# A change to a kernel

A Trainium2 kernel in Tile for eight cores. Each change is traced through the code before it is run; then its result is given, and at the end why.

## The inputs

From the reference program:

~~~python
kernel_name = 'mk_early_fusion_d1_tok_img256_r4_fdeaf4'
~~~

The reference program's inputs, by name, type and shape, before any split over the cores:

~~~text
x: bfloat16 [8, 64, 128, 64]
txt: bfloat16 [8, 32, 64]
L0_tok_W: bfloat16 [64, 1152]
L0_attn_w_qkv: bfloat16 [192, 64]
L0_attn_w_proj: bfloat16 [64, 64]
L0_attn_b_proj: bfloat16 [64]
L0_ffn_gate_w: bfloat16 [64, 8]
L0_ffn_gate_b: bfloat16 [8]
L0_ffn_W1: bfloat16 [8, 64, 128]
L0_ffn_b1: bfloat16 [8, 128]
L0_ffn_W2: bfloat16 [8, 128, 64]
L0_ffn_b2: bfloat16 [8, 64]
~~~

## The kernel

This version passes the check below. Lines that stand in the diff are not repeated here, as marked.

~~~python
import numpy as np
import concourse.bass as bass
import concourse.tile as tile
from concourse import mybir
F32 = mybir.dt.float32
F16 = mybir.dt.float16
BF16 = mybir.dt.bfloat16
I32 = mybir.dt.int32
ALU = mybir.AluOpType
ACTF = mybir.ActivationFunctionType
# ... lines 11 to 16 stand in the diff
def kernel(tc, ins, outs):
    nc = tc.nc
    x, txt = ins["x"], ins["txt"]
    out = outs[0]
    p = np.arange(16)[None, :]
    f = np.arange(9)[:, None]
    ang = 2 * np.pi * f * p / 16
    dft_np = np.concatenate([np.cos(ang) / 4, -np.sin(ang) / 4], 0).astype(np.float16)
# ... lines 25 to 30 stand in the diff
    c_const = nc.inline_tensor(const_np, name="c_const")
    with (
        tc.sbuf_pool(name="const", bufs=1) as cp,
        tc.sbuf_pool(name="work", bufs=2) as wk,
        tc.sbuf_pool(name="pp", bufs=4) as ppool,
        tc.psum_pool(name="ps", bufs=2) as ps,
        tc.psum_pool(name="pm", bufs=3) as pm,
        tc.psum_pool(name="po", bufs=1) as po,
        tc.manual_schedule(engines={ENG.PE, ENG.Activation, ENG.DVE, ENG.SP}),
    ):
        eps = cp.tile([128, 1], F32, name="eps")
        nc.vector.memset(eps[:], 1e-5)
        warm = cp.tile([128, 1], F32, name="warm")
        nc.scalar.activation(warm[:], eps[:], ACTF.Sqrt)
        dft = cp.tile([18, 16], F16, name="dft")
        nc.sync.dma_start(out=dft[:], in_=c_dft[:, :])
        wf = cp.tile([18, 64, 64], BF16, name="wf")
        nc.sync.dma_start(out=wf[:], in_=ins["L0_tok_W"][:, :].rearrange("d (r c) -> r d c", r=18))
# ... lines 49 to 55 stand in the diff
        nc.gpsimd.dma_start(out=wqkv[:], in_=ins["L0_attn_w_qkv"][:, :].rearrange("(s r) c -> r s c", s=3))
        tx = cp.tile([32, 64], BF16, name="tx")
        nc.gpsimd.dma_start(out=tx[:], in_=txt[0])
        xs = cp.tile([128, 17, 4, 64], BF16, name="xs")
        xv = x[0].rearrange("c (n h j) v -> h c n (j v)", n=16, h=2, j=4)
        xsf = xs[:].rearrange("p n j v -> p n (j v)")
# ... lines 62 to 78 stand in the diff
        nc.sync.dma_start(out=b2[:], in_=ins["L0_ffn_b2"][:, :])
        wqT = cp.tile([64, 4, 32], BF16, name="wqT")
        wkT = cp.tile([64, 4, 32], BF16, name="wkT")
        nc.vector.memset(wqT[:], 0.0)
        nc.vector.memset(wkT[:], 0.0)
        vbd = cp.tile([128, 4, 17], F16, name="vbd")
        nc.vector.memset(vbd[:], 0.0)
        kbd = cp.tile([128, 4, 32], BF16, name="kbd")
        nc.vector.memset(kbd[:], 0.0)
        qbd = cp.tile([128, 4, 32], BF16, name="qbd")
        nc.vector.memset(qbd[:], 0.0)
        nmx = cp.tile([128, 1056], BF16, name="nmx")
        nc.vector.memset(nmx[:], 0.0)
        kone = cp.tile([128, 1], F32, name="kone")
# ... lines 93 to 100 stand in the diff
            nc.gpsimd.memset(vbd[32 * h:32 * h + 32, h, 16:17], 1.0)
        wvT = cp.tile([64, 64], BF16, name="wvT")
# ... lines 103 to 114 stand in the diff
        h_sb = cp.tile([128, 9, 64], F32, name="h_sb")
        h1 = cp.tile([128, 9, 64], F32, name="h1")
        obs = {
            0: cp.tile([128, 5, 64], BF16, name="ob0"),
# ... lines 119 to 125 stand in the diff
            P = src.shape[0]
            st = wk.tile([128, 4, 6], F32, name="st" + tag, tag="st")
            mv = wk.tile([128, 4, 2], F32, name="mv" + tag, tag="mv", bufs=4)
            for i in range(n):
                nc.vector.bn_stats(st[:P, i, :], src[:, i, :])
            for i in range(n):
                nc.vector.bn_aggr(mv[:P, i, :], st[:P, i, :])
            return mv
        def rstd_act(mv, P, n, tag):
            v = wk.tile([128, 4], F32, name="v" + tag, tag="v")
            y = wk.tile([128, 4], F32, name="y" + tag, tag="y", bufs=4)
            nc.scalar.activation(v[:P, :n], mv[:P, :n, 1], ACTF.Sqrt, bias=eps[:P])
            nc.vector.reciprocal(y[:P, :n], v[:P, :n])
            return y
        def rstd_dve(mv, P, n, tag):
            v = wk.tile([128, 4], F32, name="v" + tag, tag="v")
            y = wk.tile([128, 4], F32, name="y" + tag, tag="y", bufs=4)
            t = wk.tile([128, 4], F32, name="t" + tag, tag="t")
            ti = wk.tile([128, 4], I32, name="ti" + tag, tag="ti")
            nc.vector.tensor_scalar(v[:P, :n], mv[:P, :n, 1], 1e-5, None, op0=ALU.add)
            nc.vector.tensor_scalar(ti[:P, :n], v[:P, :n].bitcast(I32), 1, None, op0=ALU.logical_shift_right)
            nc.vector.tensor_scalar(y[:P, :n].bitcast(I32), ti[:P, :n], -1.0, float(0x5F3759DF), op0=ALU.mult, op1=ALU.add)
            for _ in range(2):
                nc.vector.tensor_tensor(t[:P, :n], y[:P, :n], y[:P, :n], op=ALU.mult)
                nc.vector.scalar_tensor_tensor(t[:P, :n], t[:P, :n], -0.5, v[:P, :n], op0=ALU.mult, op1=ALU.mult)
                nc.vector.scalar_tensor_tensor(y[:P, :n], t[:P, :n], 1.5, y[:P, :n], op0=ALU.add, op1=ALU.mult)
            return y
        def apply(src, dst, mv, y, i0, n):
            P = src.shape[0]
            for i in range(n):
                d, sr = dst[:, i], src[:, i, :]
                if len(d.shape) == 3:
                    sr = sr.unsqueeze(1).to_broadcast([P, 2, 64])
                nc.vector.tensor_scalar(d, sr, mv[:P, i0 + i, 0:1], y[:P, i0 + i:i0 + i + 1], op0=ALU.subtract, op1=ALU.mult)
        def transposes(src, n, tag):
            P = src.shape[0]
            tp = misc([64, 512], F16, "tp" + tag)
# ... lines 163 to 183 stand in the diff
        nc.vector.tensor_scalar(wqT[:, :, 1:17], wt[:, 0, :].rearrange("p (h d) -> p h d", h=4), 0.25, None, op0=ALU.mult)
        nc.vector.tensor_copy(wkT[:, :, 1:17], wt[:, 1, :].rearrange("p (h d) -> p h d", h=4))
        wq2 = wqT[:].rearrange("p h d -> p (h d)")
        wk2 = wkT[:].rearrange("p h d -> p (h d)")
        gr = misc([64, 2, 64], F32, "gr")
        for i, w in enumerate((wqT, wkT)):
            wd = cp.tile([64, 64], BF16, name=f"wd{i}")
            nc.gpsimd.tensor_copy(wd[:].rearrange("p (h d) -> p h d", h=4), w[:, :, 1:17])
            nc.tensor.matmul(gr[:, i, :], lhsT=wd[:], rhs=wd[:], start=True, stop=True)
        nc.vector.tensor_copy(wvT[:], wt[:, 2, :])
        nc.vector.tensor_copy(h_sb[0:32, 8, :], tx[:])
# ... lines 195 to 211 stand in the diff
        rs = cp.tile([64, 1], F32, name="rs")
        nc.vector.tensor_reduce(rs[:], gk[:], axis=AX.X, op=ALU.add)
        hself = cp.tile([64, 4], F32, name="hself")
        nc.gpsimd.tensor_copy(hself[:], hsel)
# ... lines 216 to 239 stand in the diff
            kB = cp.tile([128, 1056], BF16, name="kB")
            hc = cp.tile([128, 2, 64], F32, name="hcB")
# ... lines 242 to 248 stand in the diff
                apply(hc[:], hb[:], mv, y, 0, 2)
                tp = transposes(hb[:], 2, f"B{c}")
                nc.vector.tensor_copy(hnB[:, 256 * c:256 * c + 256], tp[:, 0:256])
            nc.vector.tensor_copy(hnB[:, 1024:1056], hnT[:, 1024:1056])
            for lo in (0, 352, 704):
                qk = ps.tile([128, 2, 512], F32, tag="s", name=f"qkB{lo}")
                nc.tensor.matmul(qk[:, 0, 0:352], lhsT=wq2, rhs=hnB[:, lo:lo + 352], start=True, stop=True)
                nc.tensor.matmul(qk[:, 1, 0:352], lhsT=wk2, rhs=hnB[:, lo:lo + 352], start=True, stop=True)
                nc.vector.tensor_copy(qB[:, lo:lo + 352], qk[:, 0, 0:352])
                nc.vector.tensor_copy(kB[:, lo:lo + 352], qk[:, 1, 0:352])
            nm = cp.tile([128, 4, 32], BF16, name="nmB")
            nc.vector.memset(nm[:], 0.0)
            ma = cp.tile([128, 2], F32, name="maB")
            for t in range(9):
                P = 32 if t == 8 else 128
                for h in range(4):
                    r = slice(32 * h, 32 * h + 32)
                    lq = qB[r, 128 * t:128 * t + P]
                    s = ps.tile([128, 2, 512], F32, tag="s", name=f"sB{t}_{h}")
                    for j in range(2):
                        nc.tensor.matmul(s[0:P, j, :], lhsT=lq, rhs=kB[r, 512 * j:512 * j + 512], start=True, stop=True)
                    s2 = misc([128, 32], F32, f"sxB{t}_{h}")
                    nc.tensor.matmul(s2[0:P], lhsT=lq, rhs=kB[r, 1024:1056], start=True, stop=True)
                    nc.vector.tensor_reduce(ma[0:P, 0:1], s[0:P].rearrange("p a b -> p (a b)"), axis=AX.X, op=ALU.max)
                    nc.vector.tensor_reduce(ma[0:P, 1:2], s2[0:P], axis=AX.X, op=ALU.max)
                    nc.vector.tensor_tensor(ma[0:P, 0:1], ma[0:P, 0:1], ma[0:P, 1:2], op=ALU.max)
                    nc.vector.tensor_scalar(nm[0:P, h, 0:1], ma[0:P, 0:1], -1.0, None, op0=ALU.mult)
                nt = misc([128, 128], BF16, f"ntB{t}")
                nc.tensor.transpose(nt[:, 0:P], nm[0:P].rearrange("p h d -> p (h d)"), identb[0:P, 0:P])
# ... lines 278 to 296 stand in the diff
                nc.tensor.matmul(vp[:, t, :], lhsT=hnT[:, 256 * c + 128 * t:256 * c + 128 * t + 128], rhs=wvT[:], start=True, stop=True)
            nc.vector.tensor_copy(va[:, 2 * c:2 * c + 2, :, 0:16], vp[:].rearrange("p t (h d) -> p t h d", h=4))
        kbd2 = kbd[:].rearrange("p h d -> p (h d)")
        qbd2 = qbd[:].rearrange("p h d -> p (h d)")
        def front_text():
            qk_t = misc([128, 128], F32, "qk_t")
            tcols = hnT[:, 1024:1056]
            nc.tensor.matmul(qk_t[:, 0:32], lhsT=wq2, rhs=tcols, start=True, stop=True)
            nc.tensor.matmul(qk_t[:, 32:64], lhsT=wk2, rhs=tcols, start=True, stop=True)
            for h in range(4):
                r = slice(32 * h, 32 * h + 32)
                nc.tensor.matmul(qk_t[r, 64:80], lhsT=tcols, rhs=wvT[:, 16 * h:16 * h + 16], start=True, stop=True)
            for h in range(4):
                r = slice(32 * h, 32 * h + 32)
                nc.vector.tensor_tensor(qbd[r, h, :], qk_t[r, 0:32], nmx[r, 1024:1056], op=ALU.add)
                nc.vector.tensor_scalar(kbd[r, h, :], qk_t[r, 32:64], kone[r], None, op0=ALU.add)
                nc.vector.tensor_copy(vbd[r, h, 0:16], qk_t[r, 64:80])
            wp = misc([64, 64], BF16, "wp")
# ... lines 315 to 333 stand in the diff
        COL = {0: 0, 2: 512, 3: 768, 1: 1024}
        o_ps = {}
        started = set()
        def av(c, idx, lhsT, rhs):
            if c not in o_ps:
                o_ps[c] = po.tile([128, 4, 4, 17], F32, tag="o", name=f"o{c}")
            nc.tensor.matmul(o_ps[c][idx], lhsT=lhsT, rhs=rhs, start=c not in started, stop=False, skip_group_check=True)
            started.add(c)
        class Unit:
            def __init__(self, c, qt, nq, kts, hp):
                self.a = (c, qt, nq, kts, hp)
            def S(self):
# ... lines 346 to 355 stand in the diff
                nc.scalar.activation(self.p[:], self.s[:], ACTF.Exp)
            def AV(self):
                c, qt, nq, kts, hp = self.a
                w = 128 * nq
                for j in range(2):
                    h = 2 * hp + j
                    for ki, kt in enumerate(kts):
                        for t in range(nq):
                            av(c, np.s_[:, qt + t - T0[c], h, :], self.p[:, j, w * ki + 128 * t:w * ki + 128 * t + 128], va[:, kt, h, :])
        class TextKeys:
            def __init__(self, c):
                self.c = c
            def S(self):
                c = self.c
                w = 128 * NT[c]
                self.s = ps.tile([128, 512], F32, tag="s", name=f"sx{c}")
                nc.tensor.matmul(self.s[:, 0:w], lhsT=kbd2, rhs=q_sb[:, COL[c]:COL[c] + w], start=True, stop=True)
            def E(self):
                w = 128 * NT[self.c]
                self.p = ppool.tile([128, 512], BF16, tag="pt", name=f"px{self.c}")
                nc.scalar.activation(self.p[:, 0:w], self.s[:, 0:w], ACTF.Exp)
            def AV(self):
                for t in range(NT[self.c]):
                    av(self.c, np.s_[:, t, :, :], self.p[:, 128 * t:128 * t + 128], vbd[:])
        class TextQueries:
            def S(self):
                self.s = ps.tile([128, 8, 128], F32, tag="s", name="st")
                for kt in range(8):
                    nc.tensor.matmul(self.s[:, kt, :], lhsT=k_sb[:, 128 * kt:128 * kt + 128], rhs=qbd2, start=True, stop=True)
                self.s2 = misc([128, 128], F32, "stt")
                nc.tensor.matmul(self.s2[:], lhsT=kbd2, rhs=qbd2, start=True, stop=True)
            def E(self):
                self.p = ppool.tile([128, 8, 128], BF16, tag="pt", name="ptx")
                nc.scalar.activation(self.p[:], self.s[:], ACTF.Exp)
                self.p2 = ppool.tile([128, 128], BF16, tag="ptt", name="ptt", bufs=1)
                nc.scalar.activation(self.p2[:], self.s2[:], ACTF.Exp)
            def AV(self):
                for h in range(4):
# ... lines 394 to 400 stand in the diff
            rc = wk.tile([128, 16], F32, name=f"rc{c}", tag="rc")
            ov = o[0:P, 0:n].rearrange("p t h d -> p (t h) d")
            nc.vector.reciprocal(rc[0:P, 0:4 * n], ov[:, :, 16])
            on = wk.tile([128, 4, 64], F16, name=f"on{c}", tag="on")
# ... lines 405 to 435 stand in the diff
            z = wk.tile([128, 4, 8], F32, name=f"z{c}", tag="z")
# ... lines 437 to 443 stand in the diff
            nc.vector.tensor_scalar(dn[0:P, 0:n], th[0:P, 0:n], -1.0, 1.0, op0=ALU.mult, op1=ALU.add)
            nc.vector.reciprocal(dn[0:P, 0:n], dn[0:P, 0:n])
            nc.vector.scalar_tensor_tensor(th[0:P, 0:n], th[0:P, 0:n], 1.0, dn[0:P, 0:n], op0=ALU.add, op1=ALU.mult)
            sm = wk.tile([128, 4], F32, name=f"sm{c}", tag="sm")
            nc.vector.tensor_reduce(sm[0:P, 0:n], th[0:P, 0:n], axis=AX.X, op=ALU.add)
            nc.vector.reciprocal(sm[0:P, 0:n], sm[0:P, 0:n])
            nc.vector.tensor_tensor(th[0:P, 0:n], th[0:P, 0:n], mk[0:P, 0:n], op=ALU.mult)
# ... lines 451 to 467 stand in the diff
            def up(self):
                P, c0 = self.P, COL[self.c] + self.P * self.t
                self.s = ps.tile([128, 2, 4, 128], F32, tag="s", name="m" + self.n)
                for e in range(8):
                    j = e % 2
                    nc.tensor.matmul(self.s[:, j, e // 2, 0:P], lhsT=w1c[64 * j:64 * j + 64, e, :], rhs=x2T[64 * j:64 * j + 64, c0:c0 + P], start=True, stop=True)
            def gelu(self):
                P = self.P
                self.hid = wk.tile([128, 2, 4, 128], BF16, name="hid" + self.n, tag="hid", bufs=5)
                nc.scalar.activation(self.hid[:, :, :, 0:P], self.s[:, :, :, 0:P], ACTF.Gelu)
            def down(self):
                P = self.P
                self.y = misc([128, 8, 64], F32, "y" + self.n)
                for e in range(8):
                    nc.tensor.matmul(self.y[0:P, e, :], lhsT=self.hid[:, e % 2, e // 2, 0:P], rhs=w2[:, e, :], start=True, stop=True)
            def scale(self):
# ... lines 484 to 498 stand in the diff
            F = 320 if c == 0 else 64 * n
            every = cp.tile([128, 8, F], BF16, name=f"every{c}")
            with tc.collective(replica_groups=[list(range(8))], shared_outs=[every[:]], sems=1) as cc:
# ... lines 502 to 510 stand in the diff
        for kts in ((0, 1),):
            units += [Unit(0, 0, 2, kts, 0), Unit(0, 0, 2, kts, 1), Unit(0, 2, 2, kts, 0), Unit(0, 2, 2, kts, 1)]
        for kt in range(2, 8):
# ... lines 514 to 537 stand in the diff
        front_v(0)
# ... lines 539 to 599 stand in the diff
~~~

## The check

Each version is built for the chip and then run in the instruction-level simulator with its race detector on. The run must end, and the outputs must be finite and agree with the reference within bounds. A version can fail by a data race, a semaphore race, a deadlock, NaN or inf, wrong values, a read of memory that it has not written, or a refusal by the build. The simulator fills memory that was never written with NaN and refuses most reads of bytes that still belong to an earlier tile. Tile gives a tile its slot at its first write; tiles of one tag take their slots in the order in which the code first writes them, while other ready work may be reordered; a deadlock over slots is found when the kernel is built.

## Change 1, to the kernel above

~~~diff
--- before.py
+++ after.py
@@ -11,6 +11,7 @@
 AX = mybir.AxisListType
 ENG = mybir.EngineType
 SAFE = (74.0 / 64.0) ** 2
+SHIFT = 0.125
 def input_shard_spec():
     m = ("core_a", "core_b", "hbm")
     return {"x": (m, None, None, None), "txt": (m, None, None)}
@@ -25,6 +26,7 @@
     const_np = np.zeros((128, 324), np.float16)
     const_np[:, 0:128] = np.eye(128)
     const_np[0:64, 128:192] = const_np[0:64, 192:256] = np.eye(64) - 1.0 / 64
+    const_np[64, 128:256] = 1.0 / (64 * SHIFT)
     const_np[0:64, 256:320] = np.kron(np.eye(4), np.ones((16, 16)))
     const_np[0:64, 320:324] = np.kron(np.eye(4), np.ones((16, 1)))
     c_dft = nc.inline_tensor(dft_np, name="c_dft")
@@ -49,7 +51,7 @@
         cst = cp.tile([128, 324], F16, name="cst")
         nc.gpsimd.dma_start(out=cst[:], in_=c_const[:, :])
         ident = cst[:, 0:128]
-        cen = cst[0:64, 128:256]
+        cen = cst[0:65, 128:256]
         hmask = cst[0:64, 256:320]
         hsel = cst[0:64, 320:324]
         wqkv = cp.tile([64, 3, 64], BF16, name="wqkv")
@@ -62,17 +64,15 @@
         for lo, hi in ((0, 5), (5, 9), (9, 16)):
             for h in range(2):
                 nc.sync.dma_start(out=xsf[64 * h:64 * h + 64, lo:hi], in_=xv[h][:, lo:hi])
-        w1r = cp.tile([64, 1024], BF16, name="w1r")
-        b1r = cp.tile([1, 1024], BF16, name="b1r")
-        nc.sync.dma_start(out=w1r[:].rearrange("k (e m) -> k e m", e=8), in_=ins["L0_ffn_W1"][:, :, :].rearrange("e k m -> k e m"))
-        nc.sync.dma_start(out=b1r[:].rearrange("k (e m) -> k e m", e=8), in_=ins["L0_ffn_b1"][:, :].unsqueeze(0))
+        w1r = cp.tile([65, 1032], BF16, name="w1r")
+        nc.sync.dma_start(out=w1r[0:64, 0:1024].rearrange("k (e m) -> k e m", e=8), in_=ins["L0_ffn_W1"][:, :, :].rearrange("e k m -> k e m"))
+        nc.sync.dma_start(out=w1r[64:65, 0:1024].rearrange("k (e m) -> k e m", e=8), in_=ins["L0_ffn_b1"][:, :].unsqueeze(0))
+        nc.sync.dma_start(out=w1r[0:64, 1024:1032], in_=ins["L0_ffn_gate_w"][:, :])
+        nc.sync.dma_start(out=w1r[64:65, 1024:1032], in_=ins["L0_ffn_gate_b"][:].unsqueeze(0))
         wpn = cp.tile([64, 64], BF16, name="wpn")
         nc.sync.dma_start(out=wpn[:], in_=ins["L0_attn_w_proj"][:, :])
         wpa = cp.tile([65, 64], BF16, name="wpa")
         nc.sync.dma_start(out=wpa[64:65, :], in_=ins["L0_attn_b_proj"][:].unsqueeze(0))
-        gwa = cp.tile([65, 8], BF16, name="gwa")
-        nc.sync.dma_start(out=gwa[0:64, :], in_=ins["L0_ffn_gate_w"][:, :])
-        nc.sync.dma_start(out=gwa[64:65, :], in_=ins["L0_ffn_gate_b"][:].unsqueeze(0))
         w2 = cp.tile([128, 8, 64], BF16, name="w2")
         nc.sync.dma_start(out=w2[:], in_=ins["L0_ffn_W2"][:, :, :].rearrange("e k m -> k e m"))
         b2 = cp.tile([8, 64], BF16, name="b2")
@@ -93,8 +93,8 @@
         nc.vector.memset(kone[:], 0.0)
         for h in range(4):
             nc.vector.memset(kone[32 * h:32 * h + 1, :], 1.0)
-        on64 = cp.tile([1, 128], BF16, name="on64")
-        nc.gpsimd.memset(on64[:], 1.0 / 64)
+        qm = cp.tile([128, 4, 1024], BF16, name="qm")
+        nc.vector.memset(qm[:], 0.0)
         va = cp.tile([128, 8, 4, 17], F16, name="va")
         nc.gpsimd.memset(va[:, :, :, 16:17], 1.0)
         for h in range(4):
@@ -103,12 +103,10 @@
         for h in range(2):
             nc.gpsimd.tensor_copy(xs[64 * h:64 * h + 64, 16], xs[64:128, 15, 3:4, :].to_broadcast([64, 4, 64]))
         oT = cp.tile([65, 1056], F16, name="oT")
-        nc.gpsimd.memset(oT[64:65, :], 1.0)
-        x2g = cp.tile([65, 1056], F16, name="x2g")
-        nc.gpsimd.memset(x2g[64:65, :], 1.0)
         identb = cp.tile([128, 128], BF16, name="identb")
         x2T = cp.tile([128, 1056], F16, name="x2T")
         w1c = cp.tile([128, 8, 128], F16, name="w1c")
+        gwc = cp.tile([64, 8], F16, name="gwc")
         hnT = cp.tile([64, 1056], F16, name="hnT")
         q_sb = cp.tile([128, 1024], BF16, name="q_sb")
         k_sb = cp.tile([128, 1024], BF16, name="k_sb")
@@ -119,7 +117,6 @@
             2: cp.tile([128, 2, 64], BF16, name="ob2"),
             3: cp.tile([128, 2, 64], BF16, name="ob3"),
         }
-        nc.gpsimd.memset(obs[0][:, 4, :], 0.0)
         def misc(shape, dt, name):
             return pm.tile(shape, dt, tag="m", name=name)
         def stats(src, n, tag):
@@ -163,21 +160,23 @@
             for i in range(n):
                 nc.tensor.transpose(tp[:, i * P:(i + 1) * P], src[:, i, :], ident[0:P, 0:P])
             return tp
-        M = cp.tile([128, 2, 4, 64], F16, name="M")
-        mp = misc([128, 32, 16], F32, "mp")
-        for dd in range(32):
-            nc.tensor.matmul(mp[:, dd, :], lhsT=wf[:, 2 * dd:2 * dd + 2, :].rearrange("r a c -> r (a c)"), rhs=dft[:], start=True, stop=True)
-        mpv = mp[:].rearrange("p d (b h j) -> p h d b j", b=2, h=2, j=4)
-        Mv = M[:].rearrange("p b j (d t) -> p t h d b j" if False else "p b j (d t) -> p t d b j", t=2)
+        M = cp.tile([128, 2, 2, 2, 4, 16], F16, name="M")
+        for g in range(2):
+            mp = misc([128, 16, 16], F32, f"mp{g}")
+            for dd in range(16):
+                d = 32 * g + 2 * dd
+                nc.tensor.matmul(mp[:, dd, :], lhsT=wf[:, d:d + 2, :].rearrange("r a c -> r (a c)"), rhs=dft[:], start=True, stop=True)
+            mpv = mp[:].rearrange("p d (b h j) -> p h b j d", b=2, h=2, j=4)
+            for d2 in range(2):
+                for h in range(2):
+                    src = mpv[64 * d2:64 * d2 + 64, h]
+                    dst = M[64 * h:64 * h + 64, g, d2]
+                    if g == 0:
+                        nc.vector.tensor_copy(dst, src)
+                    else:
+                        nc.scalar.copy(dst, src)
+        Mv = M[:].rearrange("p g t b j d -> p b j g d t")
         nc.vector.tensor_copy(identb[:], ident)
-        for h in range(2):
-            for d2 in range(2):
-                src = mpv[64 * d2:64 * d2 + 64, h]
-                dst = Mv[64 * h:64 * h + 64, d2]
-                if d2 == 0:
-                    nc.vector.tensor_copy(dst, src)
-                else:
-                    nc.scalar.copy(dst, src)
         wt = misc([64, 4, 64], BF16, "wt")
         for s in range(3):
             nc.tensor.transpose(wt[:, s, :], wqkv[:, s, :], identb[0:64, 0:64])
@@ -195,17 +194,17 @@
         mvt = stats(h_sb[0:32, 8:9, :], 1, "t")
         yt = rstd_act(mvt, 32, 1, "t")
         hnt = wk.tile([32, 1, 64], F16, name="hnt", tag="hnt")
-        def tokens(c, hp, i0):
-            for t in range(2):
-                for a in range(2):
-                    k = 0
-                    for b in range(2):
-                        for j in range(4):
-                            nc.tensor.matmul(hp[64 * a:64 * a + 64, i0 + t, :], lhsT=xs[:, 4 * c + 2 * a + t + b, j, :], rhs=M[:, b, j, :], start=(k == 0), stop=(k == 7))
-                            k += 1
+        def tokens(tiles, hp):
+            for t, i in enumerate(tiles):
+                k = 0
+                for b in range(2):
+                    for j in range(4):
+                        for a in range(2):
+                            n = 4 * a + i if i < 4 else 8 + 4 * ((i - 4) // 2) + 2 * a + i % 2
+                            nc.tensor.matmul(hp[64 * a:64 * a + 64, t, :], lhsT=xs[:, n + b, j, :], rhs=Mv[:, b, j], start=(k == 0), stop=(k == 7))
+                        k += 1
         hp01 = misc([128, 4, 64], F32, "hp01")
-        tokens(0, hp01, 0)
-        tokens(1, hp01, 2)
+        tokens(range(4), hp01)
         gk = cp.tile([64, 64], F32, name="gk")
         nc.vector.tensor_tensor(gk[:], gr[:, 1, :], hmask, op=ALU.mult)
         nc.vector.tensor_tensor(gk[:], gr[:, 0, :], gk[:], op=ALU.mult)
@@ -216,24 +215,25 @@
         apply(h_sb[0:32, 8:9, :], hnt[:], mvt, yt, 0, 1)
         fs = misc([1, 4], F32, "fs")
         nc.tensor.matmul(fs[:], lhsT=rs[:], rhs=hself[:], start=True, stop=True)
-        fm = cp.tile([1, 1], F32, name="fm")
-        nc.vector.tensor_reduce(fm[:], fs[:], axis=AX.X, op=ALU.max)
-        flag = cp.tile([1, 1], I32, name="flag")
-        nc.vector.tensor_scalar(flag[:], fm[:], SAFE, None, op0=ALU.is_gt)
-        unsafe = nc.values_load(flag[0:1, 0:1], engines=(ENG.PE, ENG.DVE), min_val=0, max_val=1)
         mv01 = stats(hp01[:], 4, "f01")
         nc.scalar.copy(h_sb[:, 0:4, :], hp01[:])
         y01 = rstd_act(mv01, 128, 4, "f01")
         nc.scalar.activation(warm[:], eps[:], ACTF.Exp)
         hn01 = wk.tile([128, 4, 64], F16, name="hn01", tag="hn")
         apply(hp01[:], hn01[:], mv01, y01, 0, 4)
+        fm = cp.tile([1, 1], F32, name="fm")
+        nc.vector.tensor_reduce(fm[:], fs[:], axis=AX.X, op=ALU.max)
+        flag = cp.tile([1, 1], I32, name="flag")
+        nc.vector.tensor_scalar(flag[:], fm[:], SAFE, None, op0=ALU.is_gt)
+        hp23 = misc([128, 4, 64], F32, "hp23")
+        tokens(range(4, 8), hp23)
         we = ps.tile([128, 2, 512], F32, tag="s", name="we")
         for j in range(2):
-            nc.tensor.matmul(we[:, j, :], lhsT=cen, rhs=w1r[:, 512 * j:512 * j + 512], start=True, stop=False)
-            nc.tensor.matmul(we[:, j, :], lhsT=on64[:], rhs=b1r[:, 512 * j:512 * j + 512], start=False, stop=True)
+            nc.tensor.matmul(we[:, j, :], lhsT=cen, rhs=w1r[:, 512 * j:512 * j + 512], start=True, stop=True)
         nc.scalar.copy(w1c[:].rearrange("p e m -> p (e m)"), we[:].rearrange("p j m -> p (j m)"))
         tpt = transposes(hnt[:], 1, "t")
         nc.vector.tensor_copy(hnT[:, 1024:1056], tpt[:, 0:32])
+        unsafe = nc.values_load(flag[0:1, 0:1], engines=(ENG.PE, ENG.DVE), min_val=0, max_val=1)
         def row_maxima():
             hnB = cp.tile([64, 1056], F16, name="hnB")
             qB = cp.tile([128, 1056], BF16, name="qB")
@@ -242,7 +242,7 @@
             hb = cp.tile([128, 2, 64], F16, name="hbB")
             for c in range(4):
                 hp = misc([128, 2, 64], F32, f"hpB{c}")
-                tokens(c, hp, 0)
+                tokens((2 * c, 2 * c + 1), hp)
                 nc.vector.tensor_copy(hc[:], hp[:])
                 mv = stats(hc[:], 2, f"B{c}")
                 y = rstd_dve(mv, 128, 2, f"B{c}")
@@ -278,19 +278,28 @@
                 nc.vector.tensor_copy(nmx[:, 128 * t:128 * t + P], nt[:, 0:P])
         with tc.If(unsafe > 0):
             row_maxima()
+        nc.gpsimd.memset(oT[64:65, :], 1.0)
+        nc.gpsimd.memset(obs[0][:, 4, :], 0.0)
         def front_T(c, hn):
             tp = transposes(hn, 2, f"f{c}")
             nc.vector.tensor_copy(hnT[:, 256 * c:256 * c + 256], tp[:, 0:256])
-        def front_qk(c, act):
+        def front_qk(c, fast):
             cols = slice(256 * c, 256 * c + 256)
-            qk = misc([128, 2, 256], F32, f"qk{c}")
-            nc.tensor.matmul(qk[:, 0, :], lhsT=wq2, rhs=hnT[:, cols], start=True, stop=True)
-            nc.tensor.matmul(qk[:, 1, :], lhsT=wk2, rhs=hnT[:, cols], start=True, stop=True)
-            if act:
-                nc.scalar.activation(k_sb[:, cols], qk[:, 1, :], ACTF.Identity, bias=kone[:])
-            nc.vector.tensor_tensor(q_sb[:, cols], qk[:, 0, :], nmx[:, cols], op=ALU.add)
-            if not act:
-                nc.vector.tensor_scalar(k_sb[:, cols], qk[:, 1, :], kone[:], None, op0=ALU.add)
+            qp = misc([128, 256], F32, f"qp{c}")
+            nc.tensor.matmul(qp[:], lhsT=wq2, rhs=hnT[:, cols], start=True, stop=True)
+            kp = misc([128, 256], F32, f"kp{c}")
+            nc.tensor.matmul(kp[:], lhsT=wk2, rhs=hnT[:, cols], start=True, stop=True)
+            if fast:
+                nc.scalar.activation(k_sb[:, cols], kp[:], ACTF.Identity, bias=kone[:])
+                for h in range(2):
+                    r = slice(32 * h, 32 * h + 32)
+                    nc.vector.tensor_tensor(qm[r, h, cols], qp[r], nmx[r, cols], op=ALU.add)
+            else:
+                nc.vector.tensor_scalar(k_sb[:, cols], kp[:], kone[:], None, op0=ALU.add)
+            nc.vector.tensor_tensor(q_sb[:, cols], qp[:], nmx[:, cols], op=ALU.add)
+            for h in range(2 if fast else 0, 4):
+                r = slice(32 * h, 32 * h + 32)
+                nc.gpsimd.tensor_copy(qm[r, h, cols], q_sb[r, cols])
         def front_v(c):
             vp = misc([128, 2, 64], F32, f"vp{c}")
             for t in range(2):
@@ -315,19 +324,25 @@
             nc.tensor.transpose(wp[:], wpn[:], identb[0:64, 0:64])
             nc.vector.tensor_copy(wpa[0:64, :], wp[:])
         def gen_front23():
+            nc.vector.tensor_copy(h_sb[:, 4:8, :], hp23[:])
             mv = stats(h_sb[:, 4:8, :], 4, "f23")
-            yield
             y = rstd_dve(mv, 128, 4, "f23")
+            yield 1
             hn = wk.tile([128, 4, 64], F16, name="hn23", tag="hn")
             apply(h_sb[:, 4:8, :], hn[:], mv, y, 0, 4)
-            yield
+            yield 2
             for c in (2, 3):
                 front_T(c, hn[:, 2 * c - 4:2 * c - 2, :])
-                yield
+                yield 1
                 front_qk(c, False)
-                yield
-                front_v(c)
-                yield
+                yield 1
+            front_v(2)
+            front_v(3)
+            yield 1
+            wg = misc([128, 8], F32, "wg")
+            nc.tensor.matmul(wg[:], lhsT=cen, rhs=w1r[:, 1024:1032], start=True, stop=True)
+            nc.vector.tensor_copy(gwc[:], wg[0:64, :])
+            yield 1
             front_text()
         T0 = {0: 0, 2: 4, 3: 6, 1: 8}
         NT = {0: 4, 2: 2, 3: 2, 1: 1}
@@ -346,10 +361,9 @@
                 c, qt, nq, kts, hp = self.a
                 w = 128 * nq
                 self.s = ps.tile([128, 2, 512], F32, tag="s", name=f"s{c}_{qt}_{kts[0]}_{hp}")
-                for j in range(2):
-                    r = slice(64 * hp + 32 * j, 64 * hp + 32 * j + 32)
-                    for ki, kt in enumerate(kts):
-                        nc.tensor.matmul(self.s[:, j, w * ki:w * ki + w], lhsT=k_sb[r, 128 * kt:128 * kt + 128], rhs=q_sb[r, 128 * qt:128 * qt + w], start=True, stop=True)
+                for ki, kt in enumerate(kts):
+                    for j in range(2):
+                        nc.tensor.matmul(self.s[:, j, w * ki:w * ki + w], lhsT=k_sb[:, 128 * kt:128 * kt + 128], rhs=qm[:, 2 * hp + j, 128 * qt:128 * qt + w], start=True, stop=True)
             def E(self):
                 c, qt, nq, kts, hp = self.a
                 self.p = ppool.tile([128, 2, 512], BF16, tag="pt", name=f"p{c}_{qt}_{kts[0]}_{hp}")
@@ -394,7 +408,7 @@
                     for kt in range(8):
                         av(1, np.s_[0:32, 0, h, :], self.p[:, kt, 32 * h:32 * h + 32], va[:, kt, h, :])
                     av(1, np.s_[0:32, 0, h, :], self.p2[:, 32 * h:32 * h + 32], vbd[:, h, :])
-        cws = {}
+        cws, cwTs, cwBs = {}, {}, {}
         def post(c):
             n, P, t0, col = NT[c], (32 if c == 1 else 128), T0[c], COL[c]
             o = o_ps[c]
@@ -405,31 +419,30 @@
             nc.vector.tensor_tensor(
                 on[0:P, 0:n].rearrange("p t (h d) -> p (t h) d", h=4), ov[:, :, 0:16],
                 rc[0:P, 0:4 * n].unsqueeze(2).to_broadcast([P, 4 * n, 16]), op=ALU.mult)
-            yield
+            yield 1
             tp = transposes(on[0:P, 0:n], n, f"o{c}")
             nc.vector.tensor_copy(oT[0:64, col:col + n * P], tp[:, 0:n * P])
-            yield
+            yield 1
             pj = misc([128, 4, 64], F32, f"pj{c}")
             for t in range(n):
                 nc.tensor.matmul(pj[0:P, t, :], lhsT=oT[:, col + P * t:col + P * t + P], rhs=wpa[:], start=True, stop=True)
             h1c = h1[0:P, t0:t0 + n, :]
             nc.vector.tensor_tensor(h1c, pj[0:P, 0:n, :], h_sb[0:P, t0:t0 + n, :], op=ALU.add)
             mv = stats(h1c, n, f"p{c}")
-            yield
+            yield 2
             y = rstd_dve(mv, P, n, f"p{c}")
-            yield
+            yield 2
             xn = wk.tile([128, 4, 2, 64], F16, name=f"xn{c}", tag="xn")
             apply(h1c, xn[0:P, 0:n], mv, y, 0, n)
-            yield
+            yield (2 if n == 4 else 1)
             tx2 = misc([128, 512], F16, f"tx{c}")
             for i in range(n):
                 nc.tensor.transpose(tx2[:, i * P:(i + 1) * P], xn[0:P, i].rearrange("p a d -> p (a d)"), ident[0:P, 0:P])
-            nc.vector.tensor_scalar(x2T[:, col:col + n * P], tx2[:, 0:n * P], 1.0, None, op0=ALU.add)
-            nc.vector.tensor_copy(x2g[0:64, col:col + n * P], tx2[0:64, 0:n * P])
-            yield
+            nc.vector.tensor_scalar(x2T[:, col:col + n * P], tx2[:, 0:n * P], SHIFT, None, op0=ALU.add)
+            yield 1
             g = misc([128, 4, 8], F32, f"g{c}")
             for t in range(n):
-                nc.tensor.matmul(g[0:P, t, :], lhsT=x2g[:, col + P * t:col + P * t + P], rhs=gwa[:], start=True, stop=True)
+                nc.tensor.matmul(g[0:P, t, :], lhsT=x2T[0:64, col + P * t:col + P * t + P], rhs=gwc[:], start=True, stop=True)
             m8 = wk.tile([128, 4, 8], F32, name=f"m8{c}", tag="m8")
             for t in range(n):
                 nc.vector.max(m8[0:P, t, :], g[0:P, t, :])
@@ -437,7 +450,7 @@
             nc.vector.tensor_tensor(z[0:P, 0:n], g[0:P, 0:n], m8[0:P, 0:n, 0:1].to_broadcast([P, n, 8]), op=ALU.subtract)
             mk = wk.tile([128, 4, 8], F32, name=f"mk{c}", tag="mk")
             nc.vector.tensor_tensor(mk[0:P, 0:n], g[0:P, 0:n], m8[0:P, 0:n, 1:2].to_broadcast([P, n, 8]), op=ALU.is_ge)
-            yield
+            yield 1
             th = wk.tile([128, 4, 8], F32, name=f"th{c}", tag="th")
             nc.scalar.activation(th[0:P, 0:n], z[0:P, 0:n], ACTF.Tanh, scale=0.5)
             dn = wk.tile([128, 4, 8], F32, name=f"dn{c}", tag="dn")
@@ -451,17 +464,20 @@
             cw = cp.tile([128, 4, 8], F16, name=f"cw{c}")
             nc.vector.tensor_tensor(cw[0:P, 0:n], th[0:P, 0:n], sm[0:P, 0:n].unsqueeze(2).to_broadcast([P, n, 8]), op=ALU.mult)
             cws[c] = cw
-            yield
+            yield 2
             ct = misc([8, 512], F16, f"ct{c}")
             for t in range(n):
                 nc.tensor.transpose(ct[:, P * t:P * t + P], cw[0:P, t, :], ident[0:P, 0:P])
-            cwT = wk.tile([8, 512], F16, name=f"cwT{c}", tag="cwT")
+            cwT = cp.tile([8, 512], F16, name=f"cwT{c}")
             nc.vector.tensor_copy(cwT[:, 0:n * P], ct[:, 0:n * P])
-            yield
-            bb = misc([128, 4, 64], F32, f"bb{c}")
-            for t in range(n):
-                nc.tensor.matmul(bb[0:P, t, :], lhsT=cwT[:, P * t:P * t + P], rhs=b2[:], start=True, stop=True)
-            nc.vector.tensor_tensor(h1c, bb[0:P, 0:n, :], h1c, op=ALU.add)
+            cwTs[c] = cwT
+            w = 32 if c == 1 else 256
+            if c < 2:
+                cd = nc.dram_tensor(f"cw_dram{c}", [8, w], F16)
+                nc.sync.dma_start(out=cd[:, :], in_=cwT[:, 0:w])
+                cwB = cp.tile([128, 8, w], F16, name=f"cwB{c}")
+                nc.sync.dma_start(out=cwB[:], in_=cd[:, :].unsqueeze(0).to_broadcast([128, 8, w]))
+                cwBs[c] = cwB
         class Moe:
             def __init__(self, c, t):
                 self.c, self.t, self.P, self.n = c, t, (32 if c == 1 else 128), f"{c}_{t}"
@@ -484,15 +500,31 @@
                 P = self.P
                 self.ys = wk.tile([128, 8, 64], BF16, name="ys" + self.n, tag="ys", bufs=3)
                 nc.vector.tensor_tensor(self.ys[0:P], self.y[0:P], cws[self.c][0:P, self.t, :].unsqueeze(2).to_broadcast([P, 8, 64]), op=ALU.mult)
+            def start_acc(self):
+                P = self.P
+                self.a = misc([128, 64], F32, "acc" + self.n)
+                nc.tensor.matmul(self.a[0:P], lhsT=cwTs[self.c][:, P * self.t:P * self.t + P], rhs=b2[:], start=True, stop=False)
             def acc(self):
                 P = self.P
-                self.a = misc([128, 64], F32, "acc" + self.n)
+                self.start_acc()
                 for e in range(8):
-                    nc.tensor.matmul(self.a[0:P], lhsT=identb[0:P, 0:P], rhs=self.ys[0:P, e, :], start=(e == 0), stop=(e == 7))
+                    nc.tensor.matmul(self.a[0:P], lhsT=identb[0:P, 0:P], rhs=self.ys[0:P, e, :], start=False, stop=(e == 7))
+            def pool_scale(self):
+                P = self.P
+                self.hs = wk.tile([128, 2, 4, 128], BF16, name="hs" + self.n, tag="hs", bufs=2)
+                cw = cwBs[self.c][:, :, P * self.t:P * self.t + P].rearrange("p (m j) q -> p j m q", j=2)
+                for j in range(2):
+                    nc.gpsimd.tensor_tensor(self.hs[:, j, :, 0:P], self.hid[:, j, :, 0:P], cw[:, j], op=ALU.mult)
+            def direct(self):
+                P = self.P
+                self.start_acc()
+                for e in range(8):
+                    nc.tensor.matmul(self.a[0:P], lhsT=self.hs[:, e % 2, e // 2, 0:P], rhs=w2[:, e, :], start=False, stop=(e == 7))
             def fin(self):
                 P, c, t = self.P, self.c, self.t
                 ob = obs[0][0:P, 4, :] if c == 1 else obs[c][:, t, :]
                 nc.vector.tensor_tensor(ob, self.a[0:P], h1[0:P, T0[c] + t, :], op=ALU.add)
+        ov0 = out[:, 0:1024, :].rearrange("r (v s a t) d -> s a v r (t d)", v=64, s=2, a=2, t=4)
         ovr = out[:, 0:1024, :].rearrange("r (v q a t) d -> q a v r (t d)", v=64, q=4, a=2, t=2)
         def ship(c):
             n = NT[c]
@@ -502,9 +534,9 @@
                 (recv,) = cc.sems
                 inc = cc.remote_dma_broadcast_einops(every[:], obs[c][:].rearrange("p t d -> p (t d)"), remote_sem=recv, repeat="R p f -> S p R f")
                 cc.wait_inc(recv, inc, acquire=[every[:]])
-            for q in range(n // 2):
-                for a in range(2):
-                    nc.sync.dma_start(out=ovr[T0[c] // 2 + q][a], in_=every[64 * a:64 * a + 64, :, 128 * q:128 * q + 128])
+            for a in range(2):
+                dst = ov0[0][a] if c == 0 else ovr[c][a]
+                nc.sync.dma_start(out=dst, in_=every[64 * a:64 * a + 64, :, 0:64 * n])
             if c == 0:
                 nc.sync.dma_start(out=out[:, 1024:1056, :].rearrange("r p d -> p r d"), in_=every[0:32, :, 256:320])
         units = []
@@ -514,24 +546,30 @@
             units += [Unit(0, 0, 4, (kt,), 0), Unit(0, 0, 4, (kt,), 1)]
         units += [TextKeys(0)]
         e0 = len(units)
+        units += [TextQueries()]
+        e1 = len(units)
         units += [Unit(2, 4, 2, (0, 1), 0), Unit(2, 4, 2, (0, 1), 1), TextKeys(2)]
         for k in range(2, 8, 2):
             units += [Unit(2, 4, 2, (k, k + 1), 0), Unit(2, 4, 2, (k, k + 1), 1)]
         e2 = len(units)
-        units += [TextQueries()]
-        e1 = len(units)
         units += [Unit(3, 6, 2, (0, 1), 0), Unit(3, 6, 2, (0, 1), 1), TextKeys(3)]
         for k in range(2, 8, 2):
             units += [Unit(3, 6, 2, (k, k + 1), 0), Unit(3, 6, 2, (k, k + 1), 1)]
+        fill = []
+        def advance():
+            for e in list(fill):
+                e[1] -= 1
+                if e[1] <= 0:
+                    w = next(e[0], None)
+                    if w is None:
+                        fill.remove(e)
+                    else:
+                        e[1] = w
         front_T(0, hn01[:, 0:2, :])
         front_T(1, hn01[:, 2:4, :])
         front_qk(0, True)
         units[0].S()
-        front_qk(1, False)
-        hp23 = misc([128, 4, 64], F32, "hp23")
-        tokens(2, hp23, 0)
-        tokens(3, hp23, 2)
-        nc.vector.tensor_copy(h_sb[:, 4:8, :], hp23[:])
+        front_qk(1, True)
         units[0].E()
         units[1].S()
         units[1].E()
@@ -539,61 +577,90 @@
         front_v(1)
         units[0].AV()
         units[2].S()
-        fill = [gen_front23()]
+        fill.append([gen_front23(), 0])
         nu = len(units)
         for u in range(2, nu):
             if u + 1 < nu:
                 units[u + 1].S()
             units[u].E()
             units[u - 1].AV()
-            if u == e0:
-                fill.append(post(0))
-            if u == e2:
-                fill.append(post(2))
-            if u == e1:
-                fill.append(post(1))
-            for g in list(fill):
-                if next(g, StopIteration) is StopIteration:
-                    fill.remove(g)
+            for c, e in ((0, e0), (1, e1), (2, e2)):
+                if u == e:
+                    fill.append([post(c), 0])
+            advance()
         A = [Moe(1, 0)] + [Moe(0, t) for t in range(4)] + [Moe(2, 0), Moe(2, 1)]
         B = [Moe(3, 0), Moe(3, 1)]
-        A[0].up()
+        ab = A + B
+        p3 = post(3)
+        ab[0].up()
         units[-1].AV()
-        A[1].up()
+        ab[1].up()
+        next(p3)
+        advance()
+        ab[0].gelu()
+        ab[0].pool_scale()
+        next(p3)
+        advance()
+        ab[1].gelu()
+        ab[1].pool_scale()
+        ab[2].up()
+        next(p3)
+        advance()
+        ab[0].direct()
+        ab[0].fin()
+        ab[2].gelu()
+        ab[2].pool_scale()
+        ab[3].up()
+        next(p3)
+        advance()
+        ab[3].gelu()
+        ab[4].up()
+        ab[3].down()
+        ab[3].scale()
+        next(p3)
+        advance()
+        ab[4].gelu()
+        ab[5].up()
+        ab[4].down()
+        ab[4].scale()
+        next(p3)
         while fill:
-            for g in list(fill):
-                if next(g, StopIteration) is StopIteration:
-                    fill.remove(g)
-        p3 = post(3)
-        next(p3)
-        all_ = A + B
-        na = len(A)
-        for i in range(na):
-            A[i].gelu()
-            if i < 7:
-                next(p3)
-            A[i].down()
-            if i + 2 < na + 2:
-                all_[i + 2].up()
-            A[i].scale()
-            if i > 0:
-                A[i - 1].acc()
-                A[i - 1].fin()
-            if i == 5:
-                ship(0)
-        A[-1].acc()
-        A[-1].fin()
-        ship(2)
-        for m in B:
-            m.gelu()
+            advance()
+        ab[5].gelu()
+        ab[6].up()
+        next(p3)
+        ab[3].acc()
+        ab[3].fin()
+        ab[5].down()
+        ab[5].scale()
+        ab[6].gelu()
+        ab[7].up()
+        ab[4].acc()
+        ab[4].fin()
+        ab[1].direct()
+        ab[1].fin()
+        next(p3)
+        ab[7].gelu()
+        ab[8].up()
+        ab[6].down()
+        ab[6].scale()
+        ab[5].acc()
+        ab[5].fin()
+        ab[2].direct()
+        ab[2].fin()
+        ship(0)
+        ab[8].gelu()
         for _ in p3:
             pass
-        B[0].down()
-        B[0].scale()
-        B[1].down()
-        B[1].scale()
-        B[0].acc()
-        B[0].fin()
-        B[1].acc()
-        B[1].fin()
+        ab[7].down()
+        ab[7].scale()
+        ab[6].acc()
+        ab[6].fin()
+        ship(2)
+        ab[8].down()
+        ab[8].scale()
+        ab[7].acc()
+        ab[7].fin()
+        ab[8].acc()
+        ab[8].fin()
         ship(3)
~~~

### Trace

1. Hunks, in order.
- `SHIFT = 0.125`; `const_np[64, 128:256]` becomes 1/8; `cen` grows to 65 rows.
- `w1r` becomes [65, 1032] with bias and gate columns; `b1r`, `gwa`, `on64`, `x2g` go; `qm` [128,4,1024] and `gwc` [64,8] arrive.
- The memsets of `oT[64:65]` and `obs[0][:, 4, :]` move below `row_maxima`.
- `M` is relaid, with `mp` split over two `m` tiles; `tokens` takes tile lists; `hp23` and the `unsafe` load move.
- `front_qk` splits into `qp` and `kp` and fills `qm`; `gen_front23` yields counts, and both `front_v` calls follow both chunks.
- `Unit.S` contracts over 128 rows.
- `post` gates from `x2T` and `gwc`, keeps `cwT`, and bounces it through DRAM to `cwB`.
- `Moe` gains `pool_scale` and `direct`; the output views change; units reorder; a counted `advance` and a hand-written tail appear.

2. Bias folding. `we` = `cen`.T @ `w1r` gives W − mean(W) + b/(64·0.125). Multiplied by (x + 0.125) and summed over 64 features, with x mean zero from the normalization, the b term gives 64·0.125·b/8 = b, and the centred columns cancel the shift on W. The gate goes the same way through `wg[0:64, :]`. The `cst` DMA loads all 128 rows, and row 64 of `w1r` has its two DMAs. The arithmetic holds.

3. `M`. For g=0, dd=0 the columns are d=0,1; for g=1, dd=15 they are 62,63. `mpv[64 * d2:..., h]` has axes b, j, d, as `M[64 * h:..., g, d2]` has. `Mv` reads g, d, t, and 32g+2d+t runs 0..63 in order. The moving operand has three free dims against a flat 64-column output; the printed code does not show how the builder compares those shapes, so nothing rests on it.

4. `tokens`. Tile 0 uses n=0 and 4; tile 3 uses 3 and 7; tile 4 uses 8 and 10; tile 7 uses 13 and 15, with n+b up to 16, inside `xs`. Does interleaving a=0 and a=1 spoil accumulation? The Trainium skill's PSUM page says a first matmul clears bits over the bank and only the quadrants written; the halves are partitions 0-63 and 64-127, so each group keeps its bits. `ov0[0][a]` gives row 16v+4a+t, matching tiles 0..3, and `ovr[2]` gives 16v+8+2a+t, matching tiles 4 and 5.

5. `qm`. It is zeroed whole, then rows 32h..32h+31 of plane h are filled, on DVE for heads 0 and 1 when fast, else by Pool from `q_sb`. GpSimd reads only SBUF there, so the no-PSUM rule is kept. Other heads' rows of `k_sb` meet zeros in `qm`. The score equals the old 32-row one.

6. Unit indices. The first four units are 0..3. The loop `for kt in range(2, 8)` adds two each: kt=2 at 4,5; kt=3 at 6,7; kt=4 at 8,9; kt=5 at 10,11; kt=6 at 12,13; kt=7 at 14,15. `TextKeys(0)` is 16, e0=17; `TextQueries` is 17, e1=18; chunk 2 is 18..26, e2=27; chunk 3 is 27..35, nu=36.

7. `advance` trips for `[gen_front23(), 0]`. The count is lowered, and the generator runs at 0 or below.
- u=2: copy, stats, rstd; `yield 1`.
- u=3: apply; `yield 2`.
- u=4: count falls to 1, nothing runs.
- u=5: `front_T(2)`. u=6: `front_qk(2)`. u=7: `front_T(3)`. u=8: `front_qk(3)`.
- u=9: `front_v(2)`, `front_v(3)`. u=10: `wg`. u=11: `front_text`, end.

8. Do the scores read `k_sb` in time? Unit 8 (kt=4) has S at u=7, after `front_qk(2)` at the end of u=6. Unit 12 (kt=6) has S at u=11, after `front_qk(3)` at u=8. Scores are in time.

9. Do the value products read `va` in time? The body order is `units[u + 1].S()`, `units[u].E()`, `units[u - 1].AV()`, then `advance()` at the end. At u=7, `units[6].AV()` reads kt=3, from `front_v(1)` before the loop. At u=9, `units[8].AV()` runs `av(..., va[:, kt, h, :])` with kt=4. The writer of `va[:, 4:6, :, 0:16]` is `front_v(2)`, called by the `advance()` of the same u=9, so it is later in the code.

10. Could anything else have filled those bytes? The printed initializer is `nc.gpsimd.memset(va[:, :, :, 16:17], 1.0)`, column 16 only. `va` is in the bufs=1 `cp` pool under its own name, and `front_v(0)` and `front_v(1)` cover kt 0..3. Columns 0..15 of kt=4 are therefore untouched. In the old generator `front_v(2)` came directly after `front_qk(2)`, with one step per trip, at u=6. The delay comes from `yield 2` and from putting both `front_v` calls after chunk 3.

11. Could the scheduler swap them? PE and DVE are in `manual_schedule`, so code order stands on both. Dependencies follow traced order too: the read is traced first, so the later DVE copy waits for the matmul rather than the reverse. The PE reads 16 unwritten columns per head on every schedule.

12. Remaining places. `wpa`, `gwc` and `vbd` are ready at u=11, before `post(0)` starts at u=17. `TextQueries.S` at u=16 follows `front_text`. `post(0)` runs at 17,18,19,21,23,25,26,27,29, so `cwBs[0]` and `cwBs[1]` exist before the tail's `pool_scale`. `p3` has eight yields and eight `next` calls, and `ab[7].up()` follows the sixth, which writes `x2T`. `ab[1]` and `ab[2]` use q columns 0..255, within w=256.

13. `cd` is a raw `nc.dram_tensor`, written by one DMA and read by the next on SP. The Trainium skill's DMA page says the same queue does not order such a pair; only a wait on the first one's semaphore does. Whether the builder adds that wait for this tensor is not visible here, and this sits later in the run.

14. Weighing. The read of `va[:, 4, h, 0:16]` at u=9 precedes its only writer, is certain on every schedule, and comes before the DRAM bounce. Forecast: the run fails on a read of never-written SBUF. Forecast: the run fails on a read of never-written SBUF, with NaN in the accumulator as its consequence.

Verdict before the run: it reads memory that it has not written, or goes out of bounds (chance of passing: 4 in 100).

### Result

The version deadlocked.

~~~text
concourse.bass_interp.DeadlockException: Deadlock detected!
Tile hpB0_447 (needed by I-441, BassTileConditionalBlock from kernel.py::279) is waiting for a slot of tag 'm' of pool 'pm' (bufs=3); only 1 of that tag's slots is held (by hp23_358), but this control-flow block can't start until as many are free as its body uses.
If the tiles on a line above must be live at the same time, raise bufs= for their tag or give some of them another tag.
Core 0, ins I-1056, InstMatmult from kernel.py::161 deadlocked waiting for instruction I-441, BassTileConditionalBlock from kernel.py::279 to start in instruction I-1056
Core 0, ins I-1056, InstMatmult from kernel.py::161 deadlocked waiting for instruction I-1051, InstMatmult from kernel.py::277 to start in instruction I-1056
Core 0, ins I-1057, InstMatmult from kernel.py::161 deadlocked waiting for instruction I-1051, InstMatmult from kernel.py::277 to start in instruction I-1057
Core 0, ins I-1057, InstMatmult from kernel.py::161 deadlocked waiting for instruction I-1056, InstMatmult from kernel.py::161 to start in instruction I-1057
Core 0, ins I-1058, InstTensorCopy from kernel.py::285 deadlocked waiting for instruction I-1056, InstMatmult from kernel.py::161 to complete in instruction I-1058
Core 0, ins I-1058, InstTensorCopy from kernel.py::285 deadlocked waiting for instruction I-1057, InstMatmult from kernel.py::161 to complete in instruction I-1058
Core 0, ins I-1058, InstTensorCopy from kernel.py::285 deadlocked waiting for instruction I-441, BassTileConditionalBlock from kernel.py::279 to start in instruction I-1058
Core 0, ins I-1058, InstTensorCopy from kernel.py::285 deadlocked waiting for instruction I-1051, InstMatmult from kernel.py::277 to start in instruction I-1058
Core 0, ins I-1060, InstMatmult from kernel.py::161 deadlocked waiting for instruction I-1056, InstMatmult from kernel.py::161 to start in instruction I-1060
Core 0, ins I-1060, InstMatmult from kernel.py::161 deadlocked waiting for instruction
~~~

## Trying a fix

The message says that the conditional block (I-441), whose first named need is `hpB0`, cannot start while `hp23` holds one of tag `m`'s three slots. Change 1 writes `hp23` by `tokens(range(4, 8), hp23)` before `tc.If(unsafe > 0)`, but its only reader, the copy to `h_sb[:, 4:8, :]`, stands in `gen_front23`, after the block. DVE keeps code order, so the block waits for the slot and the copy for the block. The last line of the message is cut. A repair can release `hp23` before the block; copying at once keeps the early matmuls. No trace step found this. Step 9 holds separately: `units[8].AV()` at u=9 reads `va[:, 4]` before `front_v(2)`. One trip less after `apply` puts both `front_v` calls at u=8.

~~~diff
--- before.py
+++ after.py
@@ -228,4 +228,5 @@
         hp23 = misc([128, 4, 64], F32, "hp23")
         tokens(range(4, 8), hp23)
+        nc.vector.tensor_copy(h_sb[:, 4:8, :], hp23[:])
         we = ps.tile([128, 2, 512], F32, tag="s", name="we")
         for j in range(2):
@@ -325,5 +326,4 @@
             nc.vector.tensor_copy(wpa[0:64, :], wp[:])
         def gen_front23():
-            nc.vector.tensor_copy(h_sb[:, 4:8, :], hp23[:])
             mv = stats(h_sb[:, 4:8, :], 4, "f23")
             y = rstd_dve(mv, 128, 4, "f23")
@@ -331,5 +331,5 @@
             hn = wk.tile([128, 4, 64], F16, name="hn23", tag="hn")
             apply(h_sb[:, 4:8, :], hn[:], mv, y, 0, 4)
-            yield 2
+            yield 1
             for c in (2, 3):
                 front_T(c, hn[:, 2 * c - 4:2 * c - 2, :])
~~~

With the copy ahead of the block, every printed `m` tile written before it has its last reader before it too, so all three slots come free. The shorter wait moves `front_T(2)` to u=4 and both `front_v` calls to u=8, ahead of `units[8].AV()`. No tile is added, and PSUM stays at eight banks. The remaining risks are the DRAM bounce of `cwT`, the new collective tail and fp16 gate rounding, none of which the deadlocked build could test. Chance of passing: 80 in 100.

The patched version passed the check.

The run confirms that the two edits together pass; neither was run alone, and the patched version was not run on a chip. The slot cycle is gone, and `front_v(2)` now stands before the first product that reads its columns. The patch cures the fault for the check. It gives up the late copy and one trip of delay after `apply`. Calling `front_v(c)` directly after `front_qk(c, False)` would also mend the order.

## Why change 1 failed

The rule that decides the case comes from the message: a control-flow block cannot start until as many slots of a tag are free as its body uses. It is refused with one of three `m` slots held, so two free slots are too few and the body of `row_maxima` needs all three.

Before the change `hp23` was allocated and evacuated after the If, next to `front_qk(1, False)`, so it held no slot on entry to the block.

The second fault has its own rule: a generator's step runs at the end of a trip, so a writer must be due at least one trip before the product that reads its bytes.

On a chip. The build stops while the instructions are being ordered, so no program exists and nothing reaches a chip.

The trace in hindsight. Step 1 noted that "`hp23` and the `unsafe` load move", but no step asked which `m` slots were held on entry to `row_maxima`. Step 4 checked the tokens' accumulation and step 7 listed the copy at u=2, without asking what a late reader costs. `bufs=3` on `pm`, the shared tag in `misc`, the `misc` calls in the body and the copy's place after the If were all printed. Lined up, they show a slot held across the block.

Step 14 placed the `va` read first, yet a slot deadlock is found at build time, ahead of any memory read. Its forecast did not come true, and the read "on every schedule" of steps 11 and 14 overlooks that the build finds no schedule.

Steps 9 and 10 hold on the order of `units[8].AV()` and `front_v(2)`. The unwritten read that steps 11 and 14 draw from that order was not run, since the build stopped first.

To carry over. When a pool tile's allocation moves above a Tile `If` whose body draws the same tag, find the tile's last reader. If that reader is traced after the If on an engine that keeps code order across it, as DVE does here, count the held slot against what the body needs.
